# First-layer contraction cut from four K-tiles to three: single-field slots replicated into the padding, and the dense features moved to a split float32r matmul

A Trainium2 kernel in raw Bass, reviewed for correctness before it was run.

## The reference

~~~python
import numpy as np
import jax
import jax.numpy as jnp
def _softmax(x, axis=-1):
    return jax.nn.softmax(x, axis=axis)
def _gelu(x):
    return jax.nn.gelu(x, approximate=True)
def _silu(x):
    return jax.nn.silu(x)
def _sigmoid(x):
    return jax.nn.sigmoid(x)
def _layernorm(x, axis=-1, eps=1e-05):
    m = jnp.mean(x, axis=axis, keepdims=True)
    v = jnp.var(x, axis=axis, keepdims=True)
    return (x - m) / jnp.sqrt(v + eps)
def _scatter_add(tgt, idx, src, axis=0):
    return tgt.at[idx].add(src)
def _segment_sum(src, seg, n):
    return jax.ops.segment_sum(src, seg, n)
kernel_name = 'mk_dlrm_tower_d1_rec_r8_602d09'
def setup_inputs(seed: int=0):
    np.random.seed(seed)
    _w = jnp.asarray
    def _rec_inputs():
        import jax
        import jax.numpy as jnp
        _tk = jax.random.key(seed)
        dense_ctx = jax.random.normal(jax.random.fold_in(_tk, 190), (512, 16), jnp.float32)
        ids = jnp.stack([jax.random.randint(jax.random.fold_in(_tk, 200 + f), (512,), 0, v, jnp.int32) for f, v in enumerate([125000, 1000, 12500, 12500, 1250, 12500, 12500, 12500, 1250, 12500, 12500, 12500, 1000, 1000, 1250, 1000, 12500, 1000, 1250, 1000, 1000, 1000, 1000, 1000, 1000, 1000, 1000])], axis=1)
        tbl_0 = 0.05 * jax.random.normal(jax.random.fold_in(_tk, 500 + 0), (125000, 128), jnp.float32)
        tbl_1 = 0.05 * jax.random.normal(jax.random.fold_in(_tk, 500 + 1), (1000, 128), jnp.float32)
        tbl_2 = 0.05 * jax.random.normal(jax.random.fold_in(_tk, 500 + 2), (12500, 128), jnp.float32)
        tbl_3 = 0.05 * jax.random.normal(jax.random.fold_in(_tk, 500 + 3), (12500, 128), jnp.float32)
        tbl_4 = 0.05 * jax.random.normal(jax.random.fold_in(_tk, 500 + 4), (1250, 128), jnp.float32)
        tbl_5 = 0.05 * jax.random.normal(jax.random.fold_in(_tk, 500 + 5), (12500, 128), jnp.float32)
        tbl_6 = 0.05 * jax.random.normal(jax.random.fold_in(_tk, 500 + 6), (12500, 128), jnp.float32)
        tbl_7 = 0.05 * jax.random.normal(jax.random.fold_in(_tk, 500 + 7), (12500, 128), jnp.float32)
        tbl_8 = 0.05 * jax.random.normal(jax.random.fold_in(_tk, 500 + 8), (1250, 128), jnp.float32)
        tbl_9 = 0.05 * jax.random.normal(jax.random.fold_in(_tk, 500 + 9), (12500, 128), jnp.float32)
        tbl_10 = 0.05 * jax.random.normal(jax.random.fold_in(_tk, 500 + 10), (12500, 128), jnp.float32)
        tbl_11 = 0.05 * jax.random.normal(jax.random.fold_in(_tk, 500 + 11), (12500, 128), jnp.float32)
        tbl_12 = 0.05 * jax.random.normal(jax.random.fold_in(_tk, 500 + 12), (1000, 128), jnp.float32)
        tbl_13 = 0.05 * jax.random.normal(jax.random.fold_in(_tk, 500 + 13), (1000, 128), jnp.float32)
        tbl_14 = 0.05 * jax.random.normal(jax.random.fold_in(_tk, 500 + 14), (1250, 128), jnp.float32)
        tbl_15 = 0.05 * jax.random.normal(jax.random.fold_in(_tk, 500 + 15), (1000, 128), jnp.float32)
        tbl_16 = 0.05 * jax.random.normal(jax.random.fold_in(_tk, 500 + 16), (12500, 128), jnp.float32)
        tbl_17 = 0.05 * jax.random.normal(jax.random.fold_in(_tk, 500 + 17), (1000, 128), jnp.float32)
        tbl_18 = 0.05 * jax.random.normal(jax.random.fold_in(_tk, 500 + 18), (1250, 128), jnp.float32)
        tbl_19 = 0.05 * jax.random.normal(jax.random.fold_in(_tk, 500 + 19), (1000, 128), jnp.float32)
        tbl_20 = 0.05 * jax.random.normal(jax.random.fold_in(_tk, 500 + 20), (1000, 128), jnp.float32)
        tbl_21 = 0.05 * jax.random.normal(jax.random.fold_in(_tk, 500 + 21), (1000, 128), jnp.float32)
        tbl_22 = 0.05 * jax.random.normal(jax.random.fold_in(_tk, 500 + 22), (1000, 128), jnp.float32)
        tbl_23 = 0.05 * jax.random.normal(jax.random.fold_in(_tk, 500 + 23), (1000, 128), jnp.float32)
        tbl_24 = 0.05 * jax.random.normal(jax.random.fold_in(_tk, 500 + 24), (1000, 128), jnp.float32)
        tbl_25 = 0.05 * jax.random.normal(jax.random.fold_in(_tk, 500 + 25), (1000, 128), jnp.float32)
        tbl_26 = 0.05 * jax.random.normal(jax.random.fold_in(_tk, 500 + 26), (1000, 128), jnp.float32)
        _rk = jax.random.fold_in(_tk, 7)
        W_top1 = 0.0521996 * jax.random.normal(jax.random.fold_in(_tk, 801), (367, 512), jnp.float32)
        W_top2 = 0.0441942 * jax.random.normal(jax.random.fold_in(_tk, 802), (512, 256), jnp.float32)
        W_top3 = 0.0625 * jax.random.normal(jax.random.fold_in(_tk, 803), (256, 1), jnp.float32)
        b_top1 = jnp.zeros((512,), jnp.float32)
        b_top2 = jnp.zeros((256,), jnp.float32)
        return (dense_ctx, ids, tbl_0, tbl_1, tbl_2, tbl_3, tbl_4, tbl_5, tbl_6, tbl_7, tbl_8, tbl_9, tbl_10, tbl_11, tbl_12, tbl_13, tbl_14, tbl_15, tbl_16, tbl_17, tbl_18, tbl_19, tbl_20, tbl_21, tbl_22, tbl_23, tbl_24, tbl_25, tbl_26, W_top1, b_top1, W_top2, b_top2, W_top3)
    dense_ctx, ids, tbl_0, tbl_1, tbl_2, tbl_3, tbl_4, tbl_5, tbl_6, tbl_7, tbl_8, tbl_9, tbl_10, tbl_11, tbl_12, tbl_13, tbl_14, tbl_15, tbl_16, tbl_17, tbl_18, tbl_19, tbl_20, tbl_21, tbl_22, tbl_23, tbl_24, tbl_25, tbl_26, W_top1, b_top1, W_top2, b_top2, W_top3 = _rec_inputs()
    def _L0_rec_setup():
        import jax, jax.numpy as jnp
        import numpy as np
        def _tri_indices(num_feas):
            return np.array([i * num_feas + j for j in range(1, num_feas) for i in range(j)], dtype=np.int32)
        key = jax.random.key(seed)
        batch, num_feas, embed_dim = (2048, 27, 128)
        inputs = jax.random.normal(key, (batch, num_feas, embed_dim), dtype=jnp.float32)
        return {'inputs': inputs, 'num_feas': num_feas}
    _L0_rec_all = _L0_rec_setup()
    _L0_rec_in = {k: v for k, v in _L0_rec_all.items() if k in ()}
    del _L0_rec_all
    return {'dense_ctx': dense_ctx, 'ids': ids, 'tbl_0': tbl_0, 'tbl_1': tbl_1, 'tbl_2': tbl_2, 'tbl_3': tbl_3, 'tbl_4': tbl_4, 'tbl_5': tbl_5, 'tbl_6': tbl_6, 'tbl_7': tbl_7, 'tbl_8': tbl_8, 'tbl_9': tbl_9, 'tbl_10': tbl_10, 'tbl_11': tbl_11, 'tbl_12': tbl_12, 'tbl_13': tbl_13, 'tbl_14': tbl_14, 'tbl_15': tbl_15, 'tbl_16': tbl_16, 'tbl_17': tbl_17, 'tbl_18': tbl_18, 'tbl_19': tbl_19, 'tbl_20': tbl_20, 'tbl_21': tbl_21, 'tbl_22': tbl_22, 'tbl_23': tbl_23, 'tbl_24': tbl_24, 'tbl_25': tbl_25, 'tbl_26': tbl_26, 'W_top1': W_top1, 'b_top1': b_top1, 'W_top2': W_top2, 'b_top2': b_top2, 'W_top3': W_top3}
def reference(dense_ctx, ids, tbl_0, tbl_1, tbl_2, tbl_3, tbl_4, tbl_5, tbl_6, tbl_7, tbl_8, tbl_9, tbl_10, tbl_11, tbl_12, tbl_13, tbl_14, tbl_15, tbl_16, tbl_17, tbl_18, tbl_19, tbl_20, tbl_21, tbl_22, tbl_23, tbl_24, tbl_25, tbl_26, W_top1, b_top1, W_top2, b_top2, W_top3):
    import jax
    import jax.numpy as jnp
    def _L0_rec_ref(inputs, num_feas):
        import jax, jax.numpy as jnp
        import numpy as np
        def _tri_indices(num_feas):
            return np.array([i * num_feas + j for j in range(1, num_feas) for i in range(j)], dtype=np.int32)
        dot = jnp.einsum('bnd,bmd->bnm', inputs, inputs)
        idx = jnp.asarray(_tri_indices(num_feas))
        flat = dot.reshape(inputs.shape[0], num_feas * num_feas)
        return flat[:, idx]
    e = jnp.stack([tbl_0[ids[:, 0]], tbl_1[ids[:, 1]], tbl_2[ids[:, 2]], tbl_3[ids[:, 3]], tbl_4[ids[:, 4]], tbl_5[ids[:, 5]], tbl_6[ids[:, 6]], tbl_7[ids[:, 7]], tbl_8[ids[:, 8]], tbl_9[ids[:, 9]], tbl_10[ids[:, 10]], tbl_11[ids[:, 11]], tbl_12[ids[:, 12]], tbl_13[ids[:, 13]], tbl_14[ids[:, 14]], tbl_15[ids[:, 15]], tbl_16[ids[:, 16]], tbl_17[ids[:, 17]], tbl_18[ids[:, 18]], tbl_19[ids[:, 19]], tbl_20[ids[:, 20]], tbl_21[ids[:, 21]], tbl_22[ids[:, 22]], tbl_23[ids[:, 23]], tbl_24[ids[:, 24]], tbl_25[ids[:, 25]], tbl_26[ids[:, 26]]], axis=1)
    z = _L0_rec_ref(e, 27)
    z = z.reshape(z.shape[0], -1)
    h = jnp.concatenate([z, dense_ctx], axis=1)
    h = jnp.maximum(h @ W_top1 + b_top1, 0.0)
    h = jnp.maximum(h @ W_top2 + b_top2, 0.0)
    y = h @ W_top3
    return y
_drawn_inputs = setup_inputs
def setup_inputs(seed=0):
    import zlib
    import numpy as np
    out = dict(_drawn_inputs(seed))
    spreads = {'b_top1': (0.0, 0.1), 'b_top2': (0.0, 0.1)}
    factors = {}
    for name, (base, spread) in spreads.items():
        noise = np.random.default_rng([zlib.crc32(name.encode()), seed]).standard_normal(out[name].shape)
        drawn = base * np.exp(spread * noise) if base else spread * noise
        out[name] = jnp.asarray(drawn.astype(out[name].dtype))
    for name, factor in factors.items():
        out[name] = (out[name] * factor).astype(out[name].dtype)
    return out
~~~

## The kernel before

This version passed the check below.

~~~python
from contextlib import ExitStack
import numpy as np
import concourse.bass as bass
from concourse import mybir
P = 128
T = 4
B = T * P
F = 27
PAIRED = 24
SLOTS = 32
DENSE = 16
H1, H2 = 512, 256
HOT = 8
CH = 8
HR = 125
BATCH = 2
RING = 5
WARM = 4
RAWS = 4
SPLITS = 2 * BATCH
PER = 4
WG = [8, 8, 8, 8]
W = len(WG)
TURNS = 2
PITCH = 128
KT = 4
N1, N2 = H1 // P, H2 // P
V = [125000, 1000, 12500, 12500, 1250, 12500, 12500, 12500, 1250, 12500, 12500, 12500, 1000,
     1000, 1250, 1000, 12500, 1000, 1250, 1000, 1000, 1000, 1000, 1000, 1000, 1000, 1000]
HOT_F = [f for f in range(F) if V[f] == CH * HR][:HOT]
GAT_F = [f for f in range(F) if f not in HOT_F]
SINGLE = F - PAIRED
ORDER = GAT_F + HOT_F
NG = len(GAT_F)
GG = [list(range(a, min(a + PER, NG))) for a in range(0, NG, PER)]
BATCHES = [list(range(a, min(a + BATCH, HOT))) for a in range(0, HOT, BATCH)]
F32 = mybir.dt.float32
F32R = mybir.dt.float32r
I32 = mybir.dt.int32
U32 = mybir.dt.uint32
ALU = mybir.AluOpType
ACT = mybir.ActivationFunctionType
def parts(k):
    return [(0, CH // 2), (CH // 2, CH)] if k < BATCH else [(0, CH)]
def pieces(k, c):
    if k < BATCH:
        return (c // (CH // 2)) * len(BATCHES[0]) + k + 1
    return 2 * len(BATCHES[0]) + k - len(BATCHES[0]) + 1
def loads(b):
    return [(k,) + parts(k)[i] for i in range(len(parts(BATCHES[b][0]))) for k in BATCHES[b]]
def plan():
    turns = [(t, g) for t in range(T) for g in range(len(GG))]
    tiles = [(t, w) for t in range(T) for w in range(W)]
    queues = {"turn": list(turns), "hot": [(b, half) for b in range(len(BATCHES)) for half in range(2)],
              "dots": list(tiles), "l3": [(t, 0) for t in range(T)], "l1": [(t, 0) for t in range(T)],
              "l2": [(t, 0) for t in range(T)]}
    COPY = {"turn": 0.48, "dots": 1.6, "l1": 0.6, "l2": 0.55, "l3": 0.1}
    end, copied, steps = {}, {}, []
    gathered, pool = {}, 4.0
    now = copier = 8.5
    def due(kind, a, b):
        if kind == "hot":
            return 0.0 if a < 2 else copied["hot", a - 2, 1]
        if kind == "turn":
            if ("hot", 0, 1) not in end:
                return 1e9
            i = turns.index((a, b))
            return max(gathered.get((a, b), 1e9), copied["turn", *turns[i - TURNS]] if i >= TURNS else 0.0)
        if kind == "dots":
            i = tiles.index((a, b))
            return max(copied.get(("turn", a, len(GG) - 1), 1e9), copied.get(("hot", len(BATCHES) - 1, 1), 1e9),
                       copied["dots", *tiles[i - 2]] + 0.4 if i >= 2 else 0.0)
        if kind == "l1":
            return max(copied.get(("dots", a, W - 1), 1e9) + 0.4, copied.get(("l3", a - 1, 0), 1e9) if 0 < a < T - 1 else 0.0)
        if kind == "l2" and a == T - 2 and ("dots", T - 1, W - 1) not in end:
            return 1e9
        return copied.get(("l1" if kind == "l2" else "l2", a, 0), 1e9)
    def gather():
        nonlocal pool
        while len(gathered) < len(turns):
            t, g = turns[len(gathered)]
            if t >= 2:
                if ("turn", t - 2, g) not in end:
                    return
                pool = max(pool, end["turn", t - 2, g])
            pool += 1.04 * len(GG[g])
            gathered[t, g] = pool + (5.0 if t == 0 else 2.0)
    while any(queues.values()):
        gather()
        heads = [(kind, *queue[0]) for kind, queue in queues.items() if queue]
        step = next((x for x in heads if due(*x) <= now), None) or min(heads, key=lambda x: due(*x))
        kind, a, b = step
        queues[kind].pop(0)
        steps.append(step)
        cost = {"hot": lambda: 1.71 * len(BATCHES[a]), "turn": lambda: 0.108 * len(GG[b]),
                "dots": lambda: 0.213 * WG[b], "l1": lambda: 3.48, "l2": lambda: 1.74, "l3": lambda: 0.32}
        now = end[step] = max(now, due(*step)) + cost[kind]()
        copier = max(copier, now + 0.2) + (0.48 * len(BATCHES[a]) * (1 + b) if kind == "hot" else COPY[kind])
        copied[step] = copier
    return steps
def build(nc, ids, ids_hot, dense, tables, w1, b1, w2, b2, w3, consts, take_c, out):
    steps = plan()
    turns = [(t, g) for kind, t, g in steps if kind == "turn"]
    dots = [(t, w) for kind, t, w in steps if kind == "dots"]
    with ExitStack() as ctx:
        def sb(name, shape, dt=F32):
            return ctx.enter_context(nc.sbuf_tensor(name, shape, dt))
        def sem(name):
            return ctx.enter_context(nc.semaphore(name))
        ids_sb = sb("ids_sb", [P, T * F], I32)
        csb = sb("csb", [P, P + CH])
        mask = sb("mask", [P, KT - 1], I32)
        warm = sb("warm", [P, 512])
        idsb = sb("idsb", [P, 2, BATCH * B], I32)
        raw = sb("raw", [P, RAWS, CH, P])
        hi = sb("hi", [P, SPLITS, CH, P], F32R)
        lo = sb("lo", [P, SPLITS, CH, P], F32R)
        onehot = sb("onehot", [P, RING, BATCH * B], F32R)
        E = sb("E", [P, 2, len(GAT_F), P])
        eT = sb("eT", [P, B, SLOTS])
        G = sb("G", [P, T, KT, P])
        w1_sb = sb("w1_sb", [P, KT, H1])
        w2_sb = sb("w2_sb", [P, N1, H2])
        wb = sb("wb", [P, N1 + 2 * N2])
        dn = sb("dn", [P, T, DENSE])
        h1 = sb("h1", [P, 2, N1, P])
        h2 = sb("h2", [P, 2, N2, P])
        y = sb("y", [P, T])
        ident = csb[:, 0:P]
        ps = ctx.enter_context(nc.psum_tensor("ps", [P, 8, 512], F32))
        TURN, MLP = 4, 6
        ids_in, const_in, dense_in, w_in = sem("ids_in"), sem("const_in"), sem("dense_in"), sem("w_in")
        idsb_in = [sem(f"idsb_in{b}") for b in range(len(BATCHES))]
        piece_in = [sem(f"piece_in{i}") for i in range(sum(len(loads(b)) for b in range(len(BATCHES))))]
        gathered = {(t, g): sem(f"gathered{t}_{g}") for t in range(T) for g in range(len(GG))}
        warm_set, pads_set = sem("warm_set"), sem("pads_set")
        hi_done, lo_done = sem("hi_done"), sem("lo_done")
        onehot_done, onehot_used, hot_out = sem("onehot_done"), sem("onehot_used"), sem("hot_out")
        turn_done, turn_out = sem("turn_done"), sem("turn_out")
        dense_turned, dense_out = sem("dense_turned"), sem("dense_out")
        dots_done, base_out, dots_out = sem("dots_done"), sem("base_out"), sem("dots_out")
        l1_done, l1_out_s, l1_out_v = sem("l1_done"), sem("l1_out_s"), sem("l1_out_v")
        l2_done, l2_out_s, l2_out_v = sem("l2_done"), sem("l2_out_s"), sem("l2_out_v")
        l3_done, l3_out, stored = sem("l3_done"), sem("l3_out"), sem("stored")
        block = ctx.enter_context(nc.Block())
        def own(i, s, first, k):
            w = dots[i][1]
            ng, g0 = WG[w], sum(WG[:w])
            src = ps[32 * s:32 * s + 32, 2 * (i % 2):2 * (i % 2) + 2, :].rearrange("p k c -> p (k c)")
            src = src[:, 0:ng * PITCH].rearrange("p (g c) -> p g c", c=PITCH)
            a = s * F + first
            src = src[:, :, a:a + 4 * (k - 1) + 1:4].rearrange("p g k -> p k g")
            return src, slice(4 * g0 + s, 4 * (g0 + ng), 4), ng
        def l1_bank(t, n):
            return (0 if t == T - 1 else MLP) + n // 2
        def l2_bank(t, n):
            return (TURN if t == T - 1 else MLP) + n
        def l3_bank(t):
            return 2 if t == T - 1 else MLP
        @block.sync
        def _(sp):
            sp.dma_start(ids_sb[:, :], ids).then_inc(ids_in, 16)
            i = 0
            for b, ks in enumerate(BATCHES):
                def ids_of_batch():
                    if b >= 2:
                        sp.wait_ge(onehot_done, CH * (b - 1))
                    sp.dma_start(idsb[0:HR, b % 2, 0:len(ks) * B],
                                 ids_hot[:, ks[0] * B:(ks[-1] + 1) * B].to_broadcast([HR, len(ks) * B])
                                 ).then_inc(idsb_in[b], 16)
                if b == 1:
                    ids_of_batch()
                for k, c0, c1 in loads(b):
                    if k >= RAWS:
                        sp.wait_ge(lo_done, pieces(k - RAWS, CH - 1))
                    sp.dma_start(raw[0:HR, k % RAWS, c0:c1, :],
                                 tables[HOT_F[k]].rearrange("(p c) d -> p c d", c=CH)[:, c0:c1, :]
                                 ).then_inc(piece_in[i], 16)
                    i += 1
                    if i == 1:
                        ids_of_batch()
                        sp.dma_start(csb[:, :], consts).then_inc(const_in, 16)
                if b == 0:
                    sp.dma_start(dn[:, :, :], dense.rearrange("(p t) f -> p t f", t=T)).then_inc(dense_in, 16)
                if b >= 2:
                    ids_of_batch()
                if b == 2:
                    sp.dma_start(w1_sb[:, :, :], w1).then_inc(w_in, 16)
                    sp.dma_start(w2_sb[:, :, :], w2.rearrange("(k p) n -> p k n", p=P)).then_inc(w_in, 16)
                    sp.dma_start(wb[:, 0:N1], b1).then_inc(w_in, 16)
                    sp.dma_start(wb[:, N1:N1 + N2], b2).then_inc(w_in, 16)
                    sp.dma_start(wb[:, N1 + N2:], w3).then_inc(w_in, 16)
                    sp.dma_start(mask[:, :], take_c).then_inc(w_in, 16)
            sp.wait_ge(l3_out, T)
            sp.dma_start(out.rearrange("(p t) f -> p (t f)", t=T), y[:, :]).then_inc(stored, 16)
            sp.wait_ge(stored, 16)
        @block.gpsimd
        def _(pool):
            pool.memset(warm[:, :], 0.0).then_inc(warm_set, 1)
            pool.wait_ge(ids_in, 16)
            for t in range(T):
                for g, slots in enumerate(GG):
                    if t >= 2:
                        pool.wait_ge(turn_done, turns.index((t - 2, g)) + 1)
                    for slot in slots:
                        f = ORDER[slot]
                        pool.indirect_dma_start(
                            out=E[:, t % 2, GAT_F.index(f), :], out_offset=None, in_=tables[f],
                            in_offset=bass.IndirectOffsetOnAxis(
                                ap=ids_sb[:, t * F + f:t * F + f + 1].bitcast(U32), axis=0),
                        ).then_inc(gathered[t, g], 16)
        @block.tensor
        def _(pe):
            def hot(b, half):
                if half == 0 and b >= 2:
                    pe.wait_ge(hot_out, BATCH * (b - 1))
                for c in range(half * CH // 2, (half + 1) * CH // 2):
                    u = CH * b + c
                    pe.wait_ge(onehot_done, u + 1)
                    for j, k in enumerate(BATCHES[b]):
                        if c % (CH // 2) == 0:
                            pe.wait_ge(hi_done, pieces(k, c))
                            pe.wait_ge(lo_done, pieces(k, c))
                        cols = onehot[0:HR, u % RING, j * B:(j + 1) * B]
                        bank = (BATCH * b + j) % 4
                        pe.matmul(ps[:, bank, :], hi[0:HR, k % SPLITS, c, :], cols,
                                  start=(c == 0), stop=False)
                        mm = pe.matmul(ps[:, bank, :], lo[0:HR, k % SPLITS, c, :], cols,
                                       start=False, stop=(c == CH - 1))
                    mm.then_inc(onehot_used, 1)
            def turn(t, g):
                i = turns.index((t, g))
                pe.wait_ge(gathered[t, g], 16 * len(GG[g]))
                if i == 0:
                    pe.wait_ge(dense_out, 1)
                elif i >= TURNS:
                    pe.wait_ge(turn_out, i - TURNS + 1)
                for q, slot in enumerate(GG[g]):
                    mm = pe.transpose(ps[:, TURN + i % TURNS, q * P:(q + 1) * P],
                                      E[:, t % 2, GAT_F.index(ORDER[slot]), :], ident)
                mm.then_inc(turn_done, 1)
            def window(t, w):
                i = dots.index((t, w))
                if w == 0:
                    pe.wait_ge(turn_out, turns.index((t, len(GG) - 1)) + 1)
                    if t == 0:
                        pe.wait_ge(pads_set, 1)
                        pe.wait_ge(hot_out, HOT)
                if i >= 2:
                    pe.wait_ge(dots_out, i - 1)
                for g in range(WG[w]):
                    c0 = t * P + 4 * (sum(WG[:w]) + g)
                    at = (g % 4) * PITCH
                    mm = pe.matmul(ps[:, 2 * (i % 2) + g // 4, at:at + 4 * F],
                                   eT[:, c0:c0 + 4, :].rearrange("p s f -> p (s f)"),
                                   eT[:, c0:c0 + 4, 0:F], start=True, stop=True)
                mm.then_inc(dots_done, 1)
            def layer1(t):
                if t == 0:
                    pe.wait_ge(w_in, 96)
                elif t < T - 1:
                    pe.wait_ge(l3_out, t)
                pe.wait_ge(dots_out, dots.index((t, W - 1)) + 1)
                for n in range(N1):
                    for k in range(KT):
                        r = P if k < KT - 1 else 96 + DENSE
                        mm = pe.matmul(ps[:, l1_bank(t, n), n * P:(n + 1) * P],
                                       w1_sb[0:r, k, n * P:(n + 1) * P], G[0:r, t, k, :],
                                       start=(k == 0), stop=(k == KT - 1))
                    if n % 2:
                        mm.then_inc(l1_done, 1)
            def layer2(t):
                if t == T - 1:
                    pe.wait_ge(turn_out, len(turns))
                for k in range(N1):
                    if t < T - 1:
                        pe.wait_ge(l1_out_s, N1 * (t + 1))
                    elif k < 2:
                        pe.wait_ge(l1_out_s, N1 * t + k + 1)
                    else:
                        pe.wait_ge(l1_out_v, 1)
                    for n in range(N2):
                        mm = pe.matmul(ps[:, l2_bank(t, n), n * P:(n + 1) * P],
                                       w2_sb[:, k, n * P:(n + 1) * P], h1[:, t % 2, k, :],
                                       start=(k == 0), stop=(k == N1 - 1),
                                       skip_group_check=True)
                mm.then_inc(l2_done, 1)
            def layer3(t):
                pe.wait_ge(l2_out_s, t + 1)
                if t == T - 1:
                    pe.wait_ge(l2_out_v, 1)
                for k in range(N2):
                    mm = pe.matmul(ps[:, l3_bank(t), 0:1], h2[:, t % 2, k, :],
                                   wb[:, N1 + N2 + k:N1 + N2 + k + 1], start=(k == 0), stop=(k == N2 - 1))
                mm.then_inc(l3_done, 1)
            pe.wait_ge(warm_set, 1)
            for _ in range(WARM):
                pe.matmul(ps[:, MLP, :], warm[:, 0:P], warm[:, :], start=True, stop=True)
            pe.wait_ge(const_in, 16)
            for n, (kind, a, b) in enumerate(steps):
                if kind == "hot":
                    hot(a, b)
                elif kind == "turn":
                    turn(a, b)
                elif kind == "dots":
                    window(a, b)
                elif kind == "l1":
                    layer1(a)
                elif kind == "l2":
                    layer2(a)
                else:
                    layer3(a)
                if n == 0:
                    pe.wait_ge(dense_in, 16)
                    for t in range(T):
                        mm = pe.transpose(ps[0:DENSE, TURN, t * P:(t + 1) * P], dn[:, t, :], ident)
                    mm.then_inc(dense_turned, 1)
        @block.vector
        def _(dve):
            def low(k, c0, c1):
                dve.wait_ge(hi_done, pieces(k, c0))
                if k >= SPLITS:
                    dve.wait_ge(onehot_used, CH * ((k - SPLITS) // BATCH + 1))
                dve.tensor_tensor(lo[0:HR, k % SPLITS, c0:c1, :], raw[0:HR, k % RAWS, c0:c1, :],
                                  hi[0:HR, k % SPLITS, c0:c1, :].bitcast(F32), ALU.subtract
                                  ).then_inc(lo_done, 1)
            def columns(b, c):
                u, n = CH * b + c, len(BATCHES[b]) * B
                if c == 0:
                    dve.wait_ge(idsb_in[b], 16)
                if u >= RING:
                    dve.wait_ge(onehot_used, u - RING + 1)
                dve.tensor_scalar(onehot[0:HR, u % RING, 0:n], idsb[0:HR, b % 2, 0:n],
                                  csb[0:HR, P + c:P + c + 1], None, ALU.is_equal
                                  ).then_inc(onehot_done, 1)
            dve.memset(eT[:, :, F:SLOTS], 0.0).then_inc(pads_set, 1)
            dve.wait_ge(const_in, 16)
            for b in range(len(BATCHES)):
                mine = loads(0) if b == 0 else []
                following = loads(b + 1) if b + 1 < len(BATCHES) else []
                for c in range(CH):
                    columns(b, c)
                    while mine and c in (0, 3) and len(mine) > (len(loads(0)) // 2 if c == 0 else 0):
                        low(*mine.pop(0))
                    if following and c in (5, 7):
                        low(*following.pop(0))
            dve.wait_ge(w_in, 96)
            for i, (t, w) in enumerate(dots):
                for s in range(4):
                    dve.wait_ge(base_out, 4 * i + s + 1)
                    for m in range(4):
                        src, cols, ng = own(i, s, m, KT - 1)
                        op = dve.copy_predicated(
                            G[32 * m:32 * m + 32, t, 0:KT - 1, cols],
                            mask[32 * m:32 * m + 32, :].unsqueeze(2).to_broadcast([32, KT - 1, ng]), src)
                op.then_inc(dots_out, 1)
            dve.wait_ge(l1_done, 2 * T)
            for k in (2, 3):
                op = dve.tensor_scalar(h1[:, (T - 1) % 2, k, :], ps[:, l1_bank(T - 1, k), k * P:(k + 1) * P],
                                       wb[:, k:k + 1], 0.0, ALU.add, ALU.max)
            op.then_inc(l1_out_v, 1)
            dve.wait_ge(l2_done, T)
            dve.tensor_scalar(h2[:, (T - 1) % 2, 1, :], ps[:, l2_bank(T - 1, 1), P:2 * P], wb[:, N1 + 1:N1 + 2], 0.0,
                              ALU.add, ALU.max).then_inc(l2_out_v, 1)
        @block.scalar
        def _(act):
            def high(i, k, c0, c1):
                act.wait_ge(piece_in[i], 16)
                if k >= SPLITS:
                    act.wait_ge(onehot_used, CH * ((k - SPLITS) // BATCH + 1))
                act.copy(hi[0:HR, k % SPLITS, c0:c1, :], raw[0:HR, k % RAWS, c0:c1, :]).then_inc(hi_done, 1)
            following = list(enumerate(x for b in range(len(BATCHES)) for x in loads(b)))
            for _ in loads(0) + loads(1):
                i, x = following.pop(0)
                high(i, *x)
            act.wait_ge(dense_turned, 1)
            act.copy(G[96:96 + DENSE, :, KT - 1, :],
                     ps[0:DENSE, TURN, :].rearrange("p (t b) -> p t b", t=T)).then_inc(dense_out, 1)
            for n, (kind, a, b) in enumerate(steps):
                if kind == "hot":
                    if b == 1:
                        act.wait_ge(onehot_used, CH * (a + 1))
                    if following and (b == 1 or a > 0):
                        i, x = following.pop(0)
                        high(i, *x)
                    if b == 1:
                        for j, k in enumerate(BATCHES[a]):
                            act.copy(eT[:, :, NG + k], ps[:, (BATCH * a + j) % 4, :]).then_inc(hot_out, 1)
                elif kind == "turn":
                    s0, ns = GG[b][0], len(GG[b])
                    i = turns.index((a, b))
                    act.wait_ge(turn_done, i + 1)
                    act.copy(eT[:, a * P:(a + 1) * P, s0:s0 + ns],
                             ps[:, TURN + i % TURNS, 0:ns * P].rearrange("p (f b) -> p b f", f=ns)).then_inc(turn_out, 1)
                elif kind == "dots":
                    i = dots.index((a, b))
                    act.wait_ge(dots_done, i + 1)
                    for s in range(4):
                        for m in range(4):
                            src, cols, _ = own(i, s, PAIRED // 2 + m, KT if m < SINGLE else KT - 1)
                            op = act.copy(G[32 * m:32 * m + 32, a, 0:src.shape[1], cols], src)
                        op.then_inc(base_out, 1)
                elif kind == "l1":
                    for k in range(N1 if a < T - 1 else 2):
                        if k % 2 == 0:
                            act.wait_ge(l1_done, 2 * a + k // 2 + 1)
                        act.activation(h1[:, a % 2, k, :], ps[:, l1_bank(a, k), k * P:(k + 1) * P], ACT.Relu,
                                       bias=wb[:, k:k + 1]).then_inc(l1_out_s, 1)
                elif kind == "l2":
                    act.wait_ge(l2_done, a + 1)
                    for k in range(N2 if a < T - 1 else 1):
                        op = act.activation(h2[:, a % 2, k, :], ps[:, l2_bank(a, k), k * P:(k + 1) * P],
                                            ACT.Relu, bias=wb[:, N1 + k:N1 + k + 1])
                    op.then_inc(l2_out_s, 1)
                else:
                    act.wait_ge(l3_done, a + 1)
                    act.copy(y[:, a:a + 1], ps[:, l3_bank(a), 0:1]).then_inc(l3_out, 1)
def first_layer_rows():
    rows = np.full((P, KT), -1)
    def put(column, slot, m, k):
        a, b = sorted((ORDER[column], ORDER[slot]))
        rows[32 * m + slot, k] = b * (b - 1) // 2 + a
    half = PAIRED // 2
    for c in range(half):
        m, k = c % 4, c // 4
        for d in range(1, half + 1):
            put(c, (c + d) % PAIRED, m, k)
        for d in range(1, half):
            put(c + half, (c + half + d) % PAIRED, m, k)
    for m in range(SINGLE):
        for slot in range(PAIRED + m):
            put(PAIRED + m, slot, m, KT - 1)
    for d in range(DENSE):
        rows[96 + d, KT - 1] = F * (F - 1) // 2 + d
    assert sorted(rows[rows >= 0]) == list(range(F * (F - 1) // 2 + DENSE))
    return rows
def column_mask():
    mask = np.zeros((P, KT - 1), np.int32)
    for c in range(PAIRED // 2):
        mask[32 * (c % 4) + c + 1:32 * (c % 4) + c + PAIRED // 2 + 1, c // 4] = 1
    return mask
def kernel(**inputs):
    import concourse.bacc as bacc
    from concourse.bass_utils import run_bass_kernel_spmd
    W1 = np.asarray(inputs["W_top1"])
    rows = first_layer_rows()
    w1 = np.zeros((P, KT, H1), W1.dtype)
    w1[rows >= 0] = W1[rows[rows >= 0]]
    ids = np.asarray(inputs["ids"])
    consts = np.concatenate([np.eye(P), CH * np.arange(P)[:, None] + np.arange(CH)], 1).astype(np.float32)
    arrays = {
        "ids": ids.reshape(P, T * F),
        "ids_hot": ids.reshape(P, T, F)[:, :, HOT_F].transpose(2, 1, 0).reshape(1, HOT * B),
        "dense": inputs["dense_ctx"],
        "w1": w1,
        "b1": np.asarray(inputs["b_top1"]).reshape(N1, P).T,
        "w2": inputs["W_top2"],
        "b2": np.asarray(inputs["b_top2"]).reshape(N2, P).T,
        "w3": np.asarray(inputs["W_top3"]).reshape(N2, P).T,
        "consts": consts,
        "mask": column_mask(),
    }
    for f in range(F):
        arrays[f"tbl_{f}"] = inputs[f"tbl_{f}"]
    nc = bacc.Bacc("TRN2", target_bir_lowering=False, num_devices=1)
    aps = {}
    for name in arrays:
        a = arrays[name] = np.ascontiguousarray(arrays[name])
        aps[name] = nc.dram_tensor(f"in_{name}", a.shape, mybir.dt.from_np(a.dtype), kind="ExternalInput").ap()
    out = nc.dram_tensor("out", (B, 1), F32, kind="ExternalOutput").ap()
    build(nc, aps["ids"], aps["ids_hot"], aps["dense"], [aps[f"tbl_{f}"] for f in range(F)], aps["w1"],
          aps["b1"], aps["w2"], aps["b2"], aps["w3"], aps["consts"], aps["mask"], out)
    r = run_bass_kernel_spmd(nc, [{f"in_{n}": a for n, a in arrays.items()}], core_ids=[0])
    return r.results[0]["out"]
~~~

## The change

The change removes the fourth K-tile of the first layer. The three unpaired fields are copied into the former padding places of `eT`, so one 128-row tile per `k` holds both halves of the pairing and all products with the unpaired fields, and two spare rows take the three pairs among them. The sixteen dense features leave `G`. They are transposed in four 32-row groups, split into float32r high and low parts beside a matching split of their weights, and added by one float32r matmul that opens each accumulation group.

~~~diff
--- before.py
+++ after.py
@@ -17,21 +17,22 @@
 RING = 5
 WARM = 4
 RAWS = 4
 SPLITS = 2 * BATCH
+DENSE_AT = 4
 PER = 4
 WG = [8, 8, 8, 8]
 W = len(WG)
 TURNS = 2
 PITCH = 128
-KT = 4
+KT = 3
 N1, N2 = H1 // P, H2 // P
 V = [125000, 1000, 12500, 12500, 1250, 12500, 12500, 12500, 1250, 12500, 12500, 12500, 1000,
      1000, 1250, 1000, 12500, 1000, 1250, 1000, 1000, 1000, 1000, 1000, 1000, 1000, 1000]
 HOT_F = [f for f in range(F) if V[f] == CH * HR][:HOT]
 GAT_F = [f for f in range(F) if f not in HOT_F]
 SINGLE = F - PAIRED
-ORDER = GAT_F + HOT_F
+ORDER = GAT_F + HOT_F[SINGLE:] + HOT_F[:SINGLE]
 NG = len(GAT_F)
 GG = [list(range(a, min(a + PER, NG))) for a in range(0, NG, PER)]
 BATCHES = [list(range(a, min(a + BATCH, HOT))) for a in range(0, HOT, BATCH)]
 F32 = mybir.dt.float32
@@ -97,9 +98,9 @@
         now = end[step] = max(now, due(*step)) + cost[kind]()
         copier = max(copier, now + 0.2) + (0.48 * len(BATCHES[a]) * (1 + b) if kind == "hot" else COPY[kind])
         copied[step] = copier
     return steps
-def build(nc, ids, ids_hot, dense, tables, w1, b1, w2, b2, w3, consts, take_c, out):
+def build(nc, ids, ids_hot, dense, tables, w1, w1_dense, b1, w2, b2, w3, consts, take_c, out):
     steps = plan()
     turns = [(t, g) for kind, t, g in steps if kind == "turn"]
     dots = [(t, w) for kind, t, w in steps if kind == "dots"]
     with ExitStack() as ctx:
@@ -108,9 +109,9 @@
         def sem(name):
             return ctx.enter_context(nc.semaphore(name))
         ids_sb = sb("ids_sb", [P, T * F], I32)
         csb = sb("csb", [P, P + CH])
-        mask = sb("mask", [P, KT - 1], I32)
+        mask = sb("mask", [P, KT + 2], I32)
         warm = sb("warm", [P, 512])
         idsb = sb("idsb", [P, 2, BATCH * B], I32)
         raw = sb("raw", [P, RAWS, CH, P])
         hi = sb("hi", [P, SPLITS, CH, P], F32R)
@@ -119,38 +120,44 @@
         E = sb("E", [P, 2, len(GAT_F), P])
         eT = sb("eT", [P, B, SLOTS])
         G = sb("G", [P, T, KT, P])
         w1_sb = sb("w1_sb", [P, KT, H1])
+        w1d = sb("w1d", [P, H1])
+        w1d_parts = sb("w1d_parts", [P, H1], F32R)
+        dense_parts = sb("dense_parts", [P, T, P], F32R)
         w2_sb = sb("w2_sb", [P, N1, H2])
         wb = sb("wb", [P, N1 + 2 * N2])
         dn = sb("dn", [P, T, DENSE])
+        dn4 = sb("dn4", [P, T, 4, 32])
         h1 = sb("h1", [P, 2, N1, P])
         h2 = sb("h2", [P, 2, N2, P])
         y = sb("y", [P, T])
         ident = csb[:, 0:P]
         ps = ctx.enter_context(nc.psum_tensor("ps", [P, 8, 512], F32))
         TURN, MLP = 4, 6
         ids_in, const_in, dense_in, w_in = sem("ids_in"), sem("const_in"), sem("dense_in"), sem("w_in")
+        w1d_in = sem("w1d_in")
         idsb_in = [sem(f"idsb_in{b}") for b in range(len(BATCHES))]
         piece_in = [sem(f"piece_in{i}") for i in range(sum(len(loads(b)) for b in range(len(BATCHES))))]
         gathered = {(t, g): sem(f"gathered{t}_{g}") for t in range(T) for g in range(len(GG))}
-        warm_set, pads_set = sem("warm_set"), sem("pads_set")
+        warm_set = sem("warm_set")
         hi_done, lo_done = sem("hi_done"), sem("lo_done")
         onehot_done, onehot_used, hot_out = sem("onehot_done"), sem("onehot_used"), sem("hot_out")
         turn_done, turn_out = sem("turn_done"), sem("turn_out")
-        dense_turned, dense_out = sem("dense_turned"), sem("dense_out")
+        dense_set, dense_turned = sem("dense_set"), sem("dense_turned")
+        dense_hi, dense_lo, w1d_hi, w1d_lo = sem("dense_hi"), sem("dense_lo"), sem("w1d_hi"), sem("w1d_lo")
         dots_done, base_out, dots_out = sem("dots_done"), sem("base_out"), sem("dots_out")
         l1_done, l1_out_s, l1_out_v = sem("l1_done"), sem("l1_out_s"), sem("l1_out_v")
         l2_done, l2_out_s, l2_out_v = sem("l2_done"), sem("l2_out_s"), sem("l2_out_v")
         l3_done, l3_out, stored = sem("l3_done"), sem("l3_out"), sem("stored")
         block = ctx.enter_context(nc.Block())
-        def own(i, s, first, k):
+        def own(i, s, first, k, step=4):
             w = dots[i][1]
             ng, g0 = WG[w], sum(WG[:w])
             src = ps[32 * s:32 * s + 32, 2 * (i % 2):2 * (i % 2) + 2, :].rearrange("p k c -> p (k c)")
             src = src[:, 0:ng * PITCH].rearrange("p (g c) -> p g c", c=PITCH)
             a = s * F + first
-            src = src[:, :, a:a + 4 * (k - 1) + 1:4].rearrange("p g k -> p k g")
+            src = src[:, :, a:a + step * (k - 1) + 1:step].rearrange("p g k -> p k g")
             return src, slice(4 * g0 + s, 4 * (g0 + ng), 4), ng
         def l1_bank(t, n):
             return (0 if t == T - 1 else MLP) + n // 2
         def l2_bank(t, n):
@@ -179,14 +186,15 @@
                     i += 1
                     if i == 1:
                         ids_of_batch()
                         sp.dma_start(csb[:, :], consts).then_inc(const_in, 16)
-                if b == 0:
+                if b == 1:
                     sp.dma_start(dn[:, :, :], dense.rearrange("(p t) f -> p t f", t=T)).then_inc(dense_in, 16)
                 if b >= 2:
                     ids_of_batch()
                 if b == 2:
                     sp.dma_start(w1_sb[:, :, :], w1).then_inc(w_in, 16)
+                    sp.dma_start(w1d[:, :], w1_dense).then_inc(w1d_in, 16)
                     sp.dma_start(w2_sb[:, :, :], w2.rearrange("(k p) n -> p k n", p=P)).then_inc(w_in, 16)
                     sp.dma_start(wb[:, 0:N1], b1).then_inc(w_in, 16)
                     sp.dma_start(wb[:, N1:N1 + N2], b2).then_inc(w_in, 16)
                     sp.dma_start(wb[:, N1 + N2:], w3).then_inc(w_in, 16)
@@ -230,11 +238,9 @@
                     mm.then_inc(onehot_used, 1)
             def turn(t, g):
                 i = turns.index((t, g))
                 pe.wait_ge(gathered[t, g], 16 * len(GG[g]))
-                if i == 0:
-                    pe.wait_ge(dense_out, 1)
-                elif i >= TURNS:
+                if i >= TURNS:
                     pe.wait_ge(turn_out, i - TURNS + 1)
                 for q, slot in enumerate(GG[g]):
                     mm = pe.transpose(ps[:, TURN + i % TURNS, q * P:(q + 1) * P],
                                       E[:, t % 2, GAT_F.index(ORDER[slot]), :], ident)
@@ -243,9 +249,8 @@
                 i = dots.index((t, w))
                 if w == 0:
                     pe.wait_ge(turn_out, turns.index((t, len(GG) - 1)) + 1)
                     if t == 0:
-                        pe.wait_ge(pads_set, 1)
                         pe.wait_ge(hot_out, HOT)
                 if i >= 2:
                     pe.wait_ge(dots_out, i - 1)
                 for g in range(WG[w]):
@@ -257,17 +262,20 @@
                 mm.then_inc(dots_done, 1)
             def layer1(t):
                 if t == 0:
                     pe.wait_ge(w_in, 96)
+                    pe.wait_ge(w1d_lo, 2)
+                    pe.wait_ge(dense_lo, 1)
                 elif t < T - 1:
                     pe.wait_ge(l3_out, t)
                 pe.wait_ge(dots_out, dots.index((t, W - 1)) + 1)
                 for n in range(N1):
+                    acc = ps[:, l1_bank(t, n), n * P:(n + 1) * P]
+                    pe.matmul(acc, w1d_parts[:, n * P:(n + 1) * P], dense_parts[:, t, :],
+                              start=True, stop=False)
                     for k in range(KT):
-                        r = P if k < KT - 1 else 96 + DENSE
-                        mm = pe.matmul(ps[:, l1_bank(t, n), n * P:(n + 1) * P],
-                                       w1_sb[0:r, k, n * P:(n + 1) * P], G[0:r, t, k, :],
-                                       start=(k == 0), stop=(k == KT - 1))
+                        mm = pe.matmul(acc, w1_sb[:, k, n * P:(n + 1) * P], G[:, t, k, :],
+                                       start=False, stop=(k == KT - 1))
                     if n % 2:
                         mm.then_inc(l1_done, 1)
             def layer2(t):
                 if t == T - 1:
@@ -309,12 +317,13 @@
                 elif kind == "l2":
                     layer2(a)
                 else:
                     layer3(a)
-                if n == 0:
-                    pe.wait_ge(dense_in, 16)
+                if n == DENSE_AT:
+                    pe.wait_ge(dense_set, 1)
                     for t in range(T):
-                        mm = pe.transpose(ps[0:DENSE, TURN, t * P:(t + 1) * P], dn[:, t, :], ident)
+                        mm = pe.transpose(ps[:, MLP, t * P:(t + 1) * P],
+                                          dn4[:, t, :, :].rearrange("p q f -> p (q f)"), ident)
                     mm.then_inc(dense_turned, 1)
         @block.vector
         def _(dve):
             def low(k, c0, c1):
@@ -332,9 +341,9 @@
                     dve.wait_ge(onehot_used, u - RING + 1)
                 dve.tensor_scalar(onehot[0:HR, u % RING, 0:n], idsb[0:HR, b % 2, 0:n],
                                   csb[0:HR, P + c:P + c + 1], None, ALU.is_equal
                                   ).then_inc(onehot_done, 1)
-            dve.memset(eT[:, :, F:SLOTS], 0.0).then_inc(pads_set, 1)
+            dve.memset(dn4[:, :, :, :], 0.0)
             dve.wait_ge(const_in, 16)
             for b in range(len(BATCHES)):
                 mine = loads(0) if b == 0 else []
                 following = loads(b + 1) if b + 1 < len(BATCHES) else []
@@ -343,17 +352,36 @@
                     while mine and c in (0, 3) and len(mine) > (len(loads(0)) // 2 if c == 0 else 0):
                         low(*mine.pop(0))
                     if following and c in (5, 7):
                         low(*following.pop(0))
+                    if b == 1 and c == 1:
+                        dve.wait_ge(dense_in, 16)
+                        dve.tensor_copy(dn4[:, :, :, 0:DENSE],
+                                        dn[:, :, :].unsqueeze(2).to_broadcast([P, T, 4, DENSE])
+                                        ).then_inc(dense_set, 1)
+                    if b == 2 and c == 1:
+                        dve.wait_ge(dense_hi, 1)
+                        dve.tensor_tensor(dense_parts[64:P, :, :],
+                                          ps[64:P, MLP, :].rearrange("p (t b) -> p t b", t=T),
+                                          dense_parts[64:P, :, :].bitcast(F32), ALU.subtract
+                                          ).then_inc(dense_lo, 1)
+            dve.wait_ge(w1d_hi, 1)
+            for q in (1, 3):
+                rows = slice(32 * q, 32 * q + 32)
+                dve.tensor_tensor(w1d_parts[rows, :], w1d[rows, :], w1d_parts[rows, :].bitcast(F32),
+                                  ALU.subtract).then_inc(w1d_lo, 1)
             dve.wait_ge(w_in, 96)
             for i, (t, w) in enumerate(dots):
                 for s in range(4):
                     dve.wait_ge(base_out, 4 * i + s + 1)
                     for m in range(4):
-                        src, cols, ng = own(i, s, m, KT - 1)
-                        op = dve.copy_predicated(
-                            G[32 * m:32 * m + 32, t, 0:KT - 1, cols],
-                            mask[32 * m:32 * m + 32, :].unsqueeze(2).to_broadcast([32, KT - 1, ng]), src)
+                        src, cols, ng = own(i, s, m, KT)
+                        dve.copy_predicated(
+                            G[32 * m:32 * m + 32, t, :, cols],
+                            mask[32 * m:32 * m + 32, 0:KT].unsqueeze(2).to_broadcast([32, KT, ng]), src)
+                    src, cols, ng = own(i, s, F - 2, 2, step=1)
+                    op = dve.copy_predicated(G[0:32, t, 0:2, cols],
+                                             mask[0:32, KT:].unsqueeze(2).to_broadcast([32, 2, ng]), src)
                 op.then_inc(dots_out, 1)
             dve.wait_ge(l1_done, 2 * T)
             for k in (2, 3):
                 op = dve.tensor_scalar(h1[:, (T - 1) % 2, k, :], ps[:, l1_bank(T - 1, k), k * P:(k + 1) * P],
@@ -372,21 +400,28 @@
             following = list(enumerate(x for b in range(len(BATCHES)) for x in loads(b)))
             for _ in loads(0) + loads(1):
                 i, x = following.pop(0)
                 high(i, *x)
-            act.wait_ge(dense_turned, 1)
-            act.copy(G[96:96 + DENSE, :, KT - 1, :],
-                     ps[0:DENSE, TURN, :].rearrange("p (t b) -> p t b", t=T)).then_inc(dense_out, 1)
             for n, (kind, a, b) in enumerate(steps):
+                if n == DENSE_AT + 1:
+                    act.wait_ge(dense_turned, 1)
+                    act.copy(dense_parts[:, :, :],
+                             ps[:, MLP, :].rearrange("p (t b) -> p t b", t=T)).then_inc(dense_hi, 1)
+                if (kind, a, b) == ("hot", len(BATCHES) - 1, 0):
+                    act.wait_ge(w1d_in, 16)
+                    act.copy(w1d_parts[:, :], w1d[:, :]).then_inc(w1d_hi, 1)
                 if kind == "hot":
                     if b == 1:
                         act.wait_ge(onehot_used, CH * (a + 1))
                     if following and (b == 1 or a > 0):
                         i, x = following.pop(0)
                         high(i, *x)
                     if b == 1:
                         for j, k in enumerate(BATCHES[a]):
-                            act.copy(eT[:, :, NG + k], ps[:, (BATCH * a + j) % 4, :]).then_inc(hot_out, 1)
+                            slot = ORDER.index(HOT_F[k])
+                            places = eT[:, :, slot:slot + 1 if slot < PAIRED else SLOTS:SINGLE]
+                            act.copy(places, ps[:, (BATCH * a + j) % 4, :].unsqueeze(2)
+                                     .to_broadcast([P, B, places.shape[2]])).then_inc(hot_out, 1)
                 elif kind == "turn":
                     s0, ns = GG[b][0], len(GG[b])
                     i = turns.index((a, b))
                     act.wait_ge(turn_done, i + 1)
@@ -396,10 +431,10 @@
                     i = dots.index((a, b))
                     act.wait_ge(dots_done, i + 1)
                     for s in range(4):
                         for m in range(4):
-                            src, cols, _ = own(i, s, PAIRED // 2 + m, KT if m < SINGLE else KT - 1)
-                            op = act.copy(G[32 * m:32 * m + 32, a, 0:src.shape[1], cols], src)
+                            src, cols, _ = own(i, s, PAIRED // 2 + m, KT)
+                            op = act.copy(G[32 * m:32 * m + 32, a, :, cols], src)
                         op.then_inc(base_out, 1)
                 elif kind == "l1":
                     for k in range(N1 if a < T - 1 else 2):
                         if k % 2 == 0:
@@ -416,44 +451,52 @@
                     act.wait_ge(l3_done, a + 1)
                     act.copy(y[:, a:a + 1], ps[:, l3_bank(a), 0:1]).then_inc(l3_out, 1)
 def first_layer_rows():
     rows = np.full((P, KT), -1)
-    def put(column, slot, m, k):
+    def put(column, place, m, k):
+        slot = place if place < F else PAIRED + (place - PAIRED) % SINGLE
         a, b = sorted((ORDER[column], ORDER[slot]))
-        rows[32 * m + slot, k] = b * (b - 1) // 2 + a
+        rows[32 * m + place, k] = b * (b - 1) // 2 + a
     half = PAIRED // 2
     for c in range(half):
         m, k = c % 4, c // 4
         for d in range(1, half + 1):
             put(c, (c + d) % PAIRED, m, k)
         for d in range(1, half):
             put(c + half, (c + half + d) % PAIRED, m, k)
-    for m in range(SINGLE):
-        for slot in range(PAIRED + m):
-            put(PAIRED + m, slot, m, KT - 1)
-    for d in range(DENSE):
-        rows[96 + d, KT - 1] = F * (F - 1) // 2 + d
-    assert sorted(rows[rows >= 0]) == list(range(F * (F - 1) // 2 + DENSE))
+        for i in range(SINGLE):
+            put(c, PAIRED + i, m, k)
+            put(c + half, F + i, m, k)
+    put(25, 30, 0, 0)
+    put(26, 30, 0, 1)
+    put(26, 31, 0, 1)
+    assert sorted(rows[rows >= 0]) == list(range(F * (F - 1) // 2))
     return rows
 def column_mask():
-    mask = np.zeros((P, KT - 1), np.int32)
+    mask = np.zeros((P, KT + 2), np.int32)
     for c in range(PAIRED // 2):
         mask[32 * (c % 4) + c + 1:32 * (c % 4) + c + PAIRED // 2 + 1, c // 4] = 1
+        mask[32 * (c % 4) + PAIRED:32 * (c % 4) + F, c // 4] = 1
+    mask[30, KT:] = 1
+    mask[31, KT + 1] = 1
     return mask
 def kernel(**inputs):
     import concourse.bacc as bacc
     from concourse.bass_utils import run_bass_kernel_spmd
     W1 = np.asarray(inputs["W_top1"])
     rows = first_layer_rows()
     w1 = np.zeros((P, KT, H1), W1.dtype)
     w1[rows >= 0] = W1[rows[rows >= 0]]
+    w1_dense = np.zeros((4, 32, H1), W1.dtype)
+    w1_dense[:, 0:DENSE] = W1[F * (F - 1) // 2:]
     ids = np.asarray(inputs["ids"])
     consts = np.concatenate([np.eye(P), CH * np.arange(P)[:, None] + np.arange(CH)], 1).astype(np.float32)
     arrays = {
         "ids": ids.reshape(P, T * F),
         "ids_hot": ids.reshape(P, T, F)[:, :, HOT_F].transpose(2, 1, 0).reshape(1, HOT * B),
         "dense": inputs["dense_ctx"],
         "w1": w1,
+        "w1_dense": w1_dense.reshape(P, H1),
         "b1": np.asarray(inputs["b_top1"]).reshape(N1, P).T,
         "w2": inputs["W_top2"],
         "b2": np.asarray(inputs["b_top2"]).reshape(N2, P).T,
         "w3": np.asarray(inputs["W_top3"]).reshape(N2, P).T,
@@ -468,7 +511,7 @@
         a = arrays[name] = np.ascontiguousarray(arrays[name])
         aps[name] = nc.dram_tensor(f"in_{name}", a.shape, mybir.dt.from_np(a.dtype), kind="ExternalInput").ap()
     out = nc.dram_tensor("out", (B, 1), F32, kind="ExternalOutput").ap()
     build(nc, aps["ids"], aps["ids_hot"], aps["dense"], [aps[f"tbl_{f}"] for f in range(F)], aps["w1"],
-          aps["b1"], aps["w2"], aps["b2"], aps["w3"], aps["consts"], aps["mask"], out)
+          aps["w1_dense"], aps["b1"], aps["w2"], aps["b2"], aps["w3"], aps["consts"], aps["mask"], out)
     r = run_bass_kernel_spmd(nc, [{f"in_{n}": a for n, a in arrays.items()}], core_ids=[0])
     return r.results[0]["out"]
~~~

## The check

The check is the build for the chip, then a run in the instruction-level simulator with its race detector on. The run must end, and the outputs must be finite and agree with the reference within bounds. The ways it can end:

A. it passes
B. a data race: two accesses to the same memory (SBUF, PSUM or DRAM) that nothing orders, a PSUM bank conflict among them
C. a semaphore race: a wait that different increments can meet, or an increment or clear that is not ordered with a wait and can change what the wait sees
D. deadlock or hang: instructions wait on each other for ever, whether the build finds the cycle, the simulator stops, or the run times out
E. NaN or inf turns up in an output or on the way
F. wrong values: finite, but they differ from the reference by more than the check allows
G. a read of memory that was never written or still holds another tile's data, or an access out of bounds
H. the build refuses the kernel: no space, an operand or instruction that the hardware rules do not allow, or a check of the builder such as low-precision accumulation
I. the chip stops the program with an error

## The review, before the run

**Layout of `G` and the weights.** `ORDER` puts `HOT_F[:3]` in slots 24..26. `places` for those slots is 24/27/30, 25/28/31 and 26/29; with the five hot slots 19..23 and the gathered slots 0..18, all 32 places are written. Dropping the pad memset and `pads_set` therefore leaves no unwritten stationary column, and window 0 still waits `hot_out >= 8`.

Column c supplies rows c+1..c+12 and 24..26 through the mask. Column c+12 supplies the other paired rows and 27..29. Rows 30 and 31 take columns 25 and 26 through mask columns 3 and 4. The pair count is 276 + 72 + 3 = 351, which the assert confirms. `put(25,30)`, `put(26,30)` and `put(26,31)` resolve to slots 24, 24 and 25, matching the copies. The highest column read is 81+25+1 = 107, inside the 108 written. Unused rows hold finite dots against zero weights.

**Dense split.** After the transpose, groups 0 and 1 of `dense_parts` are high and groups 2 and 3 are low. `w1d_parts` alternates high, low, high, low. The 128-row contraction thus sums all four cross products. Rows 16..31 of each group are zero on both sides, from `dve.memset(dn4...)` and `np.zeros`. The f32r matmul has `start=True`, and the three fp32 matmuls add to the same columns.

**Order of the dense path.** `dense_in` → DVE copy → `dense_set` → PE transposes → `dense_turned` → ACT → `dense_hi` → DVE → `dense_lo` → `layer1(0)`. Bank 6 is otherwise touched only by the warm matmuls and by the MLP from `layer1(0)` on, which waits `dense_lo`. Weights run `w1d_in` → ACT → `w1d_hi` → two DVE subtractions → `w1d_lo >= 2`. `w_in` still receives six DMAs, 96.

**Deadlock.** Working `plan()` by hand gives hot(0,0), hot(0,1), turn(0,0), hot(1,0), turn(0,1), hot(1,1), turn(0,2), hot(2,0), and so on.
- PE waits `dense_set` after step 4, having used onehots 0..11. DVE sets it after u=9, which needs only `onehot_used >= 5`.
- SP reaches the dense DMA without a semaphore wait.
- ACT waits `dense_turned` before step 5. The highs that DVE needs for k=4 and k=5 come at ACT steps 1 and 3, so `low` is not stalled behind it.
- DVE waits `dense_hi` after u=17, while PE's step 5 needs onehots only up to 15.
- ACT's `w1d_in` wait precedes hot(3,0); SP issues that DMA in batch 2 after `onehot_done >= 8`.

No cycle.

**PSUM windows.** ACT and DVE stay in different quadrants through `base_out`. The extra predicated copy reads quadrant s, and `dots_out` now hangs on it as the last reader.

**Operands and space.** Two-input SBUF operations start in one partition group. Both f32r tiles are written only as F32R. About 192 KiB per partition is allocated, under the roughly 208 KiB usable.

**Least trusted place.** The added `copy_predicated(G[0:32, t, 0:2, cols], ...)` rewrites bytes in the range that the m=0 copy wrote four instructions earlier, with no semaphore between. Both are on DVE, three instructions separate them, and the masks select different rows. By the Trainium skill's "VectorE: DVE Perf Modes", an instruction whose output starts in another quadrant than the previous output is held until earlier Vector work finishes. Here the output goes from partition 96 to 0, so the chip orders the pair. A detector that demands a semaphore for any same-engine overlap would still complain.

The unsignalled `dn4` memset is safer. Later onehot increments return through `onehot_used` before the copy at u=9. The existing code already signals only the last operation of a series.

A 0.67, B 0.16, C 0.01, D 0.04, E 0.01, F 0.05, G 0.02, H 0.03, I 0.01

Forecast: A

## The result

The version failed with a data race.

~~~text
RaceCondition: Single-core race (core 0)
WRITE(G) without proper synchronization with prior op WRITE(G) which is DVE instruction #48, but this WRITE is only synchronized with DVE instructions through #45.
Prior Instruction I-1030 : DVE CopyPredicated wait:S[base_out]>=1 out=[dt.float32@G_set:[[1536, 32], [128, 3], [4, 8]]] in=[dt.int32@mask_set:[[5, 32], [1, 3], [0, 8]], dt.float32@ps_set:[[4096, 32], [4, 3], [128, 8]]] 
Current Instruction I-1034 : DVE CopyPredicated out=[dt.float32@G_set:[[1536, 32], [128, 2], [4, 8]]] in=[dt.int32@mask_set+3:[[5, 32], [1, 2], [0, 8]], dt.float32@ps_set+25:[[4096, 32], [1, 2], [128, 8]]] 
~~~

## The repair

A later version passed the same check. Against the failing version:

~~~diff
--- before.py
+++ after.py
@@ -143,9 +143,10 @@
         hi_done, lo_done = sem("hi_done"), sem("lo_done")
         onehot_done, onehot_used, hot_out = sem("onehot_done"), sem("onehot_used"), sem("hot_out")
         turn_done, turn_out = sem("turn_done"), sem("turn_out")
-        dense_set, dense_turned = sem("dense_set"), sem("dense_turned")
+        dn4_zero, dense_set, dense_turned = sem("dn4_zero"), sem("dense_set"), sem("dense_turned")
         dense_hi, dense_lo, w1d_hi, w1d_lo = sem("dense_hi"), sem("dense_lo"), sem("w1d_hi"), sem("w1d_lo")
-        dots_done, base_out, dots_out = sem("dots_done"), sem("base_out"), sem("dots_out")
+        dots_done, base_out = sem("dots_done"), sem("base_out")
+        over_done, dots_out = sem("over_done"), sem("dots_out")
         l1_done, l1_out_s, l1_out_v = sem("l1_done"), sem("l1_out_s"), sem("l1_out_v")
         l2_done, l2_out_s, l2_out_v = sem("l2_done"), sem("l2_out_s"), sem("l2_out_v")
         l3_done, l3_out, stored = sem("l3_done"), sem("l3_out"), sem("stored")
@@ -342,7 +343,7 @@
                 dve.tensor_scalar(onehot[0:HR, u % RING, 0:n], idsb[0:HR, b % 2, 0:n],
                                   csb[0:HR, P + c:P + c + 1], None, ALU.is_equal
                                   ).then_inc(onehot_done, 1)
-            dve.memset(dn4[:, :, :, :], 0.0)
+            dve.memset(dn4[:, :, :, :], 0.0).then_inc(dn4_zero, 1)
             dve.wait_ge(const_in, 16)
             for b in range(len(BATCHES)):
                 mine = loads(0) if b == 0 else []
@@ -355,6 +356,7 @@
                         low(*following.pop(0))
                     if b == 1 and c == 1:
                         dve.wait_ge(dense_in, 16)
+                        dve.wait_ge(dn4_zero, 1)
                         dve.tensor_copy(dn4[:, :, :, 0:DENSE],
                                         dn[:, :, :].unsqueeze(2).to_broadcast([P, T, 4, DENSE])
                                         ).then_inc(dense_set, 1)
@@ -375,10 +377,13 @@
                     dve.wait_ge(base_out, 4 * i + s + 1)
                     for m in range(4):
                         src, cols, ng = own(i, s, m, KT)
-                        dve.copy_predicated(
+                        op = dve.copy_predicated(
                             G[32 * m:32 * m + 32, t, :, cols],
                             mask[32 * m:32 * m + 32, 0:KT].unsqueeze(2).to_broadcast([32, KT, ng]), src)
+                        if m == 0:
+                            op.then_inc(over_done, 1)
                     src, cols, ng = own(i, s, F - 2, 2, step=1)
+                    dve.wait_ge(over_done, 4 * i + s + 1)
                     op = dve.copy_predicated(G[0:32, t, 0:2, cols],
                                              mask[0:32, KT:].unsqueeze(2).to_broadcast([32, 2, ng]), src)
                 op.then_inc(dots_out, 1)
~~~

## Which parts matter

Each of these was run through the same check:

- only the part of the repair at lines 146 to 148 (from `dense_set, dense_turned = sem("dense_set"), sem("dense_turned")`) of the failing version: failed with a data race, as before
- the repair without its part at lines 345 to 345 (from `dve.memset(dn4[:, :, :, :], 0.0)`) of the failing version: deadlocked ("DeadlockException: Deadlock detected! / simulate(): machine quiescent with 44 timeline(s) still parked — deadlock: /   core 0 I-1509: parked on SemWait { wait: SyncWait { sync_type: semaphore, id: 145, ant_name: Some("turn_done"), wait_mode: sem_ge_imm, wait_value: Some(2), wait_reg: None }, receive_overhead_ns: 8 }")
- the repair without its part at lines 358 to 358 (from `dve.tensor_copy(dn4[:, :, :, 0:DENSE],`) of the failing version: passed the check
- the repair without its part at lines 378 to 382 (from `dve.copy_predicated(`) of the failing version: failed with a data race, as before

## Why

The fault is the fifth predicated copy that the change adds to each DVE trip:

`op = dve.copy_predicated(G[0:32, t, 0:2, cols],`

The m=0 copy four instructions earlier writes `G[32 * m:32 * m + 32, t, :, cols]` with the same `t` and the same `cols`. Both writes therefore name partitions 0 to 31, `k` 0 and 1, and the same eight columns. No DVE wait stands between them. The only wait of the trip, `dve.wait_ge(base_out, 4 * i + s + 1)`, comes before the m=0 copy.

The message is about the first trip, i=0 and s=0. The prior instruction carries `wait:S[base_out]>=1`, and the current one reads `ps_set+25`, which is `s * F + F - 2` for s=0. I-1030 to I-1034 spans the m=0 copy, the three for m=1 to 3, and the added copy.

The instruction numbers can be counted. Before the window loop DVE issues:
- one memset;
- 32 one-hot operations;
- 10 `low` subtractions (4 for batch 0, then 2 for each of three batches);
- the `dn4` copy;
- the `dense_parts` subtraction;
- two `w1d_parts` subtractions.

That makes 47, so the m=0 copy is #48 and the added copy is #52. Number 45 is the last one-hot. Its completion returns to DVE through `onehot_done`, `onehot_used`, `hot_out`, `dots_done` and `base_out`. Numbers 46 and 47 raise only `w1d_lo`, which PE awaits in `layer1(0)`. The matmuls of that step cannot start before the fourth window's `dots_out`. So DVE has seen its own work only through #45, and the overlapping write is #48.

The masks share no element here. For m=0, in `k` 0 and 1, they select rows 1 to 16 and 24 to 26; the added copy selects rows 30 and 31. The printed report shows whole output patterns and no mask selection.

The old code had no such overlap, because its four DVE copies per trip go to four different partition groups.

The cure is at lines 378 to 382. The m=0 copy now does `op.then_inc(over_done, 1)`, and `dve.wait_ge(over_done, 4 * i + s + 1)` precedes the added copy. One increment per trip makes the count exact, and DVE alone raises it. Without this part the race returned. It is a real completion order, not only a silenced report. The declaration of `over_done` is needed only to name the semaphore; the declarations alone changed nothing.

`dn4_zero` has nothing to do with the fault. The repair without the wait at line 358 passed. By the code, the wait for `onehot_used` at later one-hots already shows DVE that the memset is finished.

The run without the memset's increment deadlocked for a reason of its own. In DVE's order the `dn4_zero` wait comes after one-hot 9 and before one-hot 10. In PE's order `hot(1, 0)`, which needs one-hot 10, comes before `turn(0, 1)`, whose transposes raise `turn_done` to 2. DVE waits for an increment that no instruction makes, PE waits for DVE, and the parked waiter for `turn_done` 2 waits for PE. ACT and GpSimd both have such a wait; the message does not say which it is.

A repair with `over_done` alone and no `dn4_zero` at all was not run.

## On a chip

Probably only the checker objects. The Trainium skill's "VectorE: DVE Perf Modes" gives a model, in no vendor document, by which a Vector instruction whose output starts in another quadrant than the previous output waits for all earlier Vector work; the added copy goes to partition 0 right after one to partition 96, and the two masks select different rows. No chip run is shown, and nothing shown says what a predicated copy does on a chip to bytes its mask leaves out.

## The review in hindsight

The review found the exact pair of writes, called it the least trusted place, and still forecast A with B at 0.16.

The step that went wrong is resting the forecast on "so the chip orders the pair". The held rule answers what silicon does, but the check is a simulator with a race detector. The next sentence, "A detector that demands a semaphore for any same-engine overlap would still complain", already stated the outcome, and nothing in the code was brought against it. "Three instructions separate them" and "the masks select different rows" were offered as comfort without asking whether a detector counts either.

"The existing code already signals only the last operation of a series" stands with the `dn4` memset, where it holds; it says nothing for the pair of writes to `G`. That habit shows that one signal can cover earlier operations for a waiter. It does not show that DVE may overwrite its own earlier output without any wait. The DVE copies into `G` in the kernel before the change never overlap within a trip, so they gave no precedent.

The review had the right test at hand and used it on the `dn4` memset, where a later signal returns to DVE before the copy; the run without the `dn4_zero` wait passed, which agrees with this. Applied to `G`, the test fails at once: no wait follows the m=0 copy before the added one.

## What to carry to other kernels

Off TensorE, when a change adds a write to bytes the same engine has just written, look for a wait or an explicit drain on that engine, between the two, that proves the first is finished. Program order, intervening instructions and disjoint masks did not satisfy the race detector here.

A signal that returns through another engine can provide that proof to the race detector without a new semaphore, as it did for the `dn4` memset. Judge the outcome of the check by what the check demands, and answer the question of harm on the chip separately.
